# A change to a kernel

A Trainium2 kernel in raw Bass. Each change is traced through the code before it is run; then its result is given, and at the end why.

## The inputs

The reference program's inputs, by name, type and shape:

~~~text
L0_attn_x: float32 [8, 2048, 512]
L0_attn_A: float32 [64, 64]
L0_attn_dt_A: float32 []
L0_attn_B_w: float32 [64, 512]
L0_attn_B_b: float32 [64]
L0_attn_C_w: float32 [64, 512]
L0_attn_C_b: float32 [64]
L0_attn_D_w: float32 [512, 64]
L0_attn_D_b: float32 [512]
L0_attn_conv_w: float32 [512, 1, 3]
L0_attn_conv_b: float32 [512]
L0_attn_gate_w: float32 [1024, 512]
L0_attn_gate_b: float32 [1024]
L0_attn_ln_in_g: float32 [512]
L0_attn_ln_in_b: float32 [512]
L0_attn_ln_st_g: float32 [64]
L0_attn_ln_st_b: float32 [64]
L0_ffn_W: float32 [512, 512]
L0_ffn_b: float32 [512]
L0_ffn_V_r: float32 [512, 32]
L0_ffn_C: float32 [512, 32]
~~~

## The kernel

This version passes the check below. Parts that the changes do not touch are left out, as marked.

~~~python
from contextlib import ExitStack
import numpy as np
import concourse.bass as bass
from concourse import mybir
ALU = mybir.AluOpType
ACT = mybir.ActivationFunctionType
F32 = mybir.dt.float32
I32 = mybir.dt.int32
AX_X = mybir.AxisListType.X
P = 128
B = 8
T = 2048
H = 512
S = 64
R = 32
KH = H // P
CT = 64
NC = T // CT
TOK = B * CT
# ... lines 20 to 26 stand in the diff
QT = CT // NQ
PAIRS = CT // 2
CR, CE, CD, CM, CM2, SLOT = 0, 1, 2, 2 + S, 2 + 2 * S, 2 + 3 * S
OUT = [f"out{j}" for j in range(NJ)]
D_IN = [f"d_in{q}" for q in range(NQ)]
W_IN = [f"w_in{q}" for q in range(NQ)]
VEC = ["ln_g", "ln_b", "conv_w0", "conv_w1", "conv_w2", "conv_b", "gate_b", "in_gate_b", "ffn_b"]
SMALL = {"A": (0, S), "AT": (S, S), "st_g": (2 * S, 1), "st_b": (2 * S + 1, 1), "C_b": (2 * S + 2, 1),
         "dt": (2 * S + 3, 1), "pow": (2 * S + 4, SQUARINGS), "inv": (2 * S + 4 + SQUARINGS, SQUARINGS)}
SMALL_W = 2 * S + 4 + 2 * SQUARINGS
# ... lines 37 to 41 left out
PE_Z = (0, 0, 3, 3)
PE_FFN = (1, 2, 4, 5) + tuple(range(6, 18))
# ... lines 44 to 48 left out
PE_B = range(40, 44)
PE_GATE = range(44, 60)
PE_D = (46, 50, 54, 58)
PE_C = range(60, 64)
V_CONV = (3, 4, 5, 6, 7, 8, 9, 10, 11, 12, 13, 14, 17, 18, 19, 20)
V_YS = (15, 16)
V_SG = (21, 22, 23, 24, 25, 26, 27, 28)
V_XG = (29, 30, 33, 34, 37, 38, 41, 42)
# ... lines 57 to 64 stand in the diff
PE_O_LAST = (52, 54, 61)
V_YS_LAST = (46, 49, 56)
# ... lines 67 to 80 stand in the diff
            return ctx.enter_context(nc.sbuf_tensor(name, shape, dt))
        def sem(name):
            return ctx.enter_context(nc.semaphore(name))
        ident = sb("ident", [P, P])
        gateT = sb("gateT", [P, KH, 2 * H])
        WT = sb("WT", [P, KH, H])
        BT = sb("BT", [P, KH, P])
        CwT = sb("CwT", [P, KH, P])
        DT = sb("DT", [P, H])
        vec = sb("vec", [P, len(VEC), KH])
        small = sb("small", [S, SMALL_W])
        Bb = sb("Bb", [1, S])
        ones = sb("ones", [1, P])
# ... lines 94 to 96 left out
        absrow = sb("absrow", [S, 8])
        mask = sb("mask", [S, SQUARINGS])
        pick = sb("pick", [S, SQUARINGS])
        AC = sb("AC", [S, S])
        MT = sb("MT", [S, S])
        Dcat = sb("Dcat", [P, 3 * S])
        Mscan = sb("Mscan", [P, 2, 2 * S])
        vT = sb("vT", [S, B])
        st_b_wide = sb("st_b_wide", [S, P])
# ... lines 106 to 113 left out
        y = sb("y", [P, KH, B, CT + 2])
# ... lines 115 to 121 left out
        dtok = sb("dtok", [P, NQ, 3 * S])
        dw = sb("dw", [32, CT, SLOT])
        wtok = sb("wtok", [P, NQ, CD + S])
        wr = sb("wr", [P, NQ, P])
# ... lines 126 to 132 left out
        q = sb("q", [B, 1])
        banks = [ctx.enter_context(nc.psum_tensor(f"bank{n}", [P, TOK], F32)) for n in range(8)]
        scanP = banks[0]
        tbank = {}
        for n, (what, k, _) in enumerate(T_USERS):
            tbank[what, k] = banks[1 + n % 2]
        mbank = {(what, k): banks[{"a": 3, "b": 4, "c": 7, "d": 5, "e": 6}[bank]] for what, k, _, bank in M_USERS}
        cbank = [mbank["conv", k] for k in range(KH)]
# ... lines 141 to 147 stand in the diff
            ffn_mm silu_done gate_mm gates_done g_done
            wr_done wrfill sn_done ys_done ssm_mm sg_done ofill o_done
            last_x last_wr last_wT last_sn last_ys last_ssm last_sg last_o last_add last_out""".split() + OUT + D_IN + W_IN
        s = {n: sem(n) for n in names}
        vcol = {n: i for i, n in enumerate(VEC)}
        def v_(name, k):
            return vec[:, vcol[name], k:k + 1]
        def sm(name):
            a, w = SMALL[name]
            return small[:, a:a + w]
# ... lines 158 to 177 left out
        def wait_for(eng, name, per, n, k):
            v = n * per + k
            if isinstance(v, int) and v <= 0:
                return
            eng.wait_ge(s[name], v)
# ... lines 183 to 188 left out
        def hold(eng):
            eng.sem_inc(s["held"], 1)
        def wait_bank(eng, users, what, k, i, middle):
            n = [u[:2] for u in users].index((what, k))
            bank_of = tbank if users is T_USERS else mbank
            back, at = 0, n
            while back < 4:
                at -= 1
                if at < 0:
                    at, back = len(users) - 1, back + 1
                same = bank_of[users[at][:2]] is bank_of[what, k]
                parts = parts_of(i if middle else i - back, middle)
                here = users[at][2] in parts or (parts == "z" and users[at][0] == "z")
                if same and here:
                    wait_for(eng, *released(users[at][:2], i - back))
                    return
        def load_ends(eng, b):
            p0 = CT * (b % BJ)
            ends = x[b, :, :].rearrange("(m r) h -> m r h", r=CT)[:, 0:CT:CT - 1, :]
            eng.dma_start(xc[p0:p0 + CT, b // BJ, :], ends).then_inc(s["halo_in"], 16)
        def quarter(a, q):
            return a.rearrange("p (b q t) -> p q b t", b=B, q=NQ)[:, q]
# ... lines 211 to 213 left out
        last_w = [banks[5 + q % 2] for q in range(NQ)]
        last_ssm = [banks[4 + 3 * (q % 2)] for q in range(NQ)]
        last_o = [banks[1 + q % 2] for q in range(NQ)]
        block = ctx.enter_context(nc.Block())
        @block.sync
        def _(sp):
            def load_x(dst, c, name):
                for b in range(B):
                    p0 = CT * (b % BJ)
                    sp.dma_start(dst[p0:p0 + CT, b // BJ, :], x[b, bass.ds(c * CT, CT), :]).then_inc(s[name], 16)
            for dst, src in [(small[:], small_d), (ident[:], ident_d), (vec[:], vec_d), (Bb[:], Bb_d)]:
                sp.dma_start(dst, src).then_inc(s["consts"], 16)
            for b in range(B // 2, B):
                load_ends(sp, b)
            for b in range(B // 2, B):
                p0 = CT * (b % BJ)
                sp.dma_start(xa[p0:p0 + CT, b // BJ, :], x[b, 0:CT, :]).then_inc(s["xa_in"], 16)
            by_rows = lambda a: a.rearrange("(k p) n -> p k n", p=P)
            sp.wait_ge(s["dve_cleared"], 1)
            sp.dma_start(BT[:, :, 0:S], by_rows(BT_d)).then_inc(s["bt_in"], 16)
            sp.dma_start(WT[:], by_rows(WT_d)).then_inc(s["weights_in"], 16)
            sp.dma_start(gateT[:], by_rows(gateT_d)).then_inc(s["gate_in"], 16)
            for dst, src in [(CwT[:, :, 0:S], by_rows(CwT_d)), (DT[0:WIDE, :], DT_d)]:
                sp.dma_start(dst, src).then_inc(s["gate_in"], 16)
            def send_d(c, q):
                if isinstance(c, int) and c == 0:
                    sp.wait_ge(s["pool_cleared"], 3)
# ... lines 241 to 244 left out
                wait_for(sp, "w_ready", CT, c, 2 if q == NQ - 1 else QT * (q + 1) + 2 - CT)
                sp.dma_start(dw[0:B, QT * q:QT * q + QT, CD:SLOT],
                             dtok[:, q, :]).then_inc(s[D_IN[q]], 16)
            def send_w(c, q):
                wait_for(sp, "r_ready", CT, c, QT * q + QT)
                hold(sp)
                wait_for(sp, "wr_done", NQ, c, 0)
                sp.dma_start(wtok[:, q, :],
                             dw[0:B, QT * q:QT * q + QT, 0:CD + S]).then_inc(s[W_IN[q]], 16)
            def prefetch_xa(c):
                wait_for(sp, "xn_done", NJ, c, 0)
                hold(sp)
                load_x(xa, c, "xa_in")
            def reload_x(c):
# ... lines 259 to 262 left out
                load_x(xc, c, "xc_in")
            def send_out(c, j):
                wait_for(sp, "o_done", NJ, c, j + 1)
                hold(sp)
                for h in range(BJ):
                    sp.dma_start(out[BJ * j + h, bass.ds(c * CT, CT), :],
                                 o[CT * h:CT * h + CT, j, :]).then_inc(s[OUT[j]], 16)
            def load_last_x():
                wait_for(sp, "xn_done", NJ, LAST, NJ)
                hold(sp)
                for q in range(NQ):
                    sp.dma_start(xa[:, q, :], x[:, CT * LAST + QT * q:CT * LAST + QT * (q + 1), :]
                                 ).then_inc(s["last_x"], 16)
            def send_last(q):
                wait_for(sp, "last_add", 2, q, 2)
                hold(sp)
                sp.dma_start(out[:, CT * LAST + QT * q:CT * LAST + QT * (q + 1), :], z[:, q, :]
                             ).then_inc(s["last_out"], 16)
            prefetch_xa(1)
            for q in range(NQ - 1):
                send_d(0, q)
            def iteration(i, parts, middle):
                if "C" in parts:
                    send_w(i - 1, NQ - 1)
                    reload_x(i - 1)
                if "F" in parts:
                    send_d(i, NQ - 1)
# ... lines 290 to 301 left out
                if "A" in parts:
                    for q in range(NQ - 1):
# ... lines 304 to 317 left out
            sp.wait_ge(s["last_out"], 16 * NQ)
        @block.gpsimd
        def _(pool):
            nc.gpsimd.memset(minus_half[:], -0.5).then_inc(s["pool_cleared"], 1)
            nc.gpsimd.memset(dw[:, :, CD:CM], 0.0).then_inc(s["pool_cleared"], 1)
            pool.wait_ge(s["pool_cleared"], 2)
            nc.gpsimd.memset(dw[0:B, CT - 1, CR:CR + 1], -1.0)
            nc.gpsimd.memset(dw[0:B, :, CE:CE + 1], (S * EPS) ** 0.5).then_inc(s["pool_cleared"], 1)
            pool.wait_ge(s["dve_cleared"], 1)
            def step(i, t):
                wait_for(pool, "q_ready", CT, i, t + 1)
                nc.gpsimd.tensor_tensor(dw[0:B, t, CR:CR + 1], q[:], minus_half[0:B, 0:1],
                                        ALU.pow).then_inc(s["r_ready"], 1)
            def ln_op(n, k):
# ... lines 332 to 349 left out
                first = [
                    lambda: g.tensor_scalar(nm, m0, scale[0], None, ALU.mult),
                    lambda: g.tensor_scalar(both, var, scale[1] * (1.0 + EPS), EPS * EPS, ALU.mult, ALU.add),
                    lambda: g.tensor_scalar(a, var, scale[1], EPS, ALU.mult, ALU.add),
                ]
                whole = lambda a, b: g.tensor_tensor(b, a, minus_half[:], ALU.pow)
                ins = (first + [
                    lambda: whole(both, rr),
                    lambda: g.tensor_tensor(bz, nm, rr, ALU.mult),
                    lambda: whole(a, r1),
                    lambda: g.tensor_tensor(bx, nm, r1, ALU.mult),
                ] if n < 3 else first + [
# ... lines 362 to 365 left out
                    lambda: g.tensor_tensor(bz, nm, rr, ALU.mult),
# ... lines 367 to 370 left out
                    lambda: g.tensor_tensor(bx, nm, r1, ALU.mult),
# ... lines 372 to 376 left out
            def iteration(i, parts):
                for t in range(CT):
# ... lines 379 to 391 left out
        def _(act):
# ... lines 393 to 406 left out
            def row_means(n):
                wait_for(act, "xa_in", 16 * B, n, 0)
# ... lines 409 to 420 left out
            def make_y(c, k):
                wait_for(act, "zfill", KH, c + 1, k + 1)
                wait_for(act, "xnorm_done", KH, c - 1, k + 1)
                a_(y[:, k, :, 1:CT + 1], tbank["z", k][:].rearrange("p (b t) -> p b t", b=B),
                   ACT.Identity, bias=v_("ln_b", k), scale=v_("ln_g", k)).then_inc(s["y_done"], 1)
            def copy_halo(c):
                wait_for(act, "xnorm_done", KH, c, 0)
                nc.scalar.copy(y[:, :, :, 0:CT + 2:CT + 1],
                               halo[:, :, :, bass.ds(2 * c, 2, 3)]
                               ).then_inc(s["halo_y"], 1)
            def centre_tap(c, k):
# ... lines 432 to 438 left out
                a_(cbank[k][:].rearrange("p (b t) -> p b t", b=B), y[:, k, :, 1:CT + 1],
                   ACT.Identity, bias=v_("conv_b", k), scale=v_("conv_w1", k)).then_inc(s["t1_done"], 1)
# ... lines 441 to 449 left out
            def copy_c(c, p):
                wait_for(act, "c_mm", 1, c, 1)
                wait_for(act, "ys_done", 1, c - 1, 0)
                a_(cT[p][:], mbank["c", 0][0:S, :], ACT.Identity, bias=sm("C_b"), scale=0.5).then_inc(s["cT_done"], 1)
            def copy_dT(c):
                wait_for(act, "b_mm", 1, c, 1)
                a_(dT[:].rearrange("p (q b t) -> p b q t", q=NQ, b=B),
                   mbank["b", 0][:].rearrange("p (b q t) -> p b q t", q=NQ, b=B),
# ... lines 458 to 474 left out
            def state_normalise(c):
                wait_for(act, "wrfill", 1, c, 0)
                for q in range(NQ):
# ... lines 478 to 480 left out
            def state_affine(c):
                wait_for(act, "wrfill", 1, c, 1)
                bank = tbank["wr", 0][0:S, :]
                a_(bank, bank, ACT.Identity, bias=sm("st_b"), scale=sm("st_g")).then_inc(s["sn_done"], 1)
            for dst, src in [(VT[:], VT_d), (CrT[:], CrT_d)]:
                act.dma_start(dst, src).then_inc(s["vc_in"], 16)
            for b in range(B // 2):
                load_ends(act, b)
            for b in range(B // 2):
                p0 = CT * (b % BJ)
                act.dma_start(xa[p0:p0 + CT, b // BJ, :], x[b, 0:CT, :]).then_inc(s["xa_in"], 16)
# ... lines 492 to 498 stand in the diff
                act.wait_ge(s["zfill"], k + 1)
                a_(halo[:, k, :, 1:2 * NC + 1], hbank[k][:].rearrange("p (b m) -> p b m", b=B), ACT.Identity,
                   bias=v_("ln_b", k), scale=v_("ln_g", k)).then_inc(s["y_done"], 1)
            def first_taps(c):
                for k in range(2):
                    make_y(c, k)
                for k in range(2):
                    centre_tap(c, k)
            act.wait_ge(s["halo_zeroed"], KH)
            act.wait_ge(s["y_done"], KH)
            copy_halo(0)
            act.wait_ge(s["wprime_done"], KH)
            for k in range(KH):
                make_y(0, k)
                centre_tap(0, k)
            normalise_x(0, range(NJ))
            input_gate(0, 0)
            copy_xnT(0, 0)
            copy_xnT(0, 1)
            input_gate(0, 1)
            input_gate(0, 2)
# ... lines 520 to 526 stand in the diff
            normalise_z(2)
            copy_c(0, 0)
            def iteration(i, p, parts):
                A, F, C = ("A" in parts), ("F" in parts), ("C" in parts)
                if A:
                    copy_halo(i + 1)
                    first_taps(i + 1)
                    make_y(i + 1, 2)
# ... lines 535 to 586 left out
            for q in range(NQ):
# ... lines 588 to 594 left out
                a_(bank, bank, ACT.Identity, bias=sm("st_b"), scale=sm("st_g")).then_inc(s["last_sn"], 1)
        @block.vector
        def _(dve):
            done = [0]
            def link(ins):
                done[0] += 1
                ins.then_inc(s["dve_setup"], 1)
                dve.wait_ge(s["dve_setup"], done[0])
            V = nc.vector
            V.memset(ones[:], 1.0)
            V.memset(wT[:], 0.0)
            V.memset(Mscan[:], 0.0)
            V.memset(Dcat[:], 0.0)
# ... lines 608 to 613 left out
            V.memset(st_b_wide[:], 1.0).then_inc(s["dve_cleared"], 1)
            for k in range(KH):
                V.memset(halo[:, k, :, 0:2 * NC + 2:2 * NC + 1], 0.0).then_inc(s["halo_zeroed"], 1)
            dve.wait_ge(s["consts"], 16 * 4)
            dve.wait_ge(s["dve_cleared"], 1)
            V.memset(ys[S:WIDE, :], 0.5)
            def half_stats(n, src, j, h):
                if j == 0 and h == 0:
                    wait_for(dve, "mv_done", NJ, n, 0)
                V.bn_stats(stats[:, j, h, :], src[:, j, H // 2 * h:H // 2 * (h + 1)]).then_inc(s["stats_done"], 1)
            def bn_stats(n, j, h):
                if j == 0 and h == 0:
                    wait_for(dve, "xa_in", 16 * B, n, 0)
                half_stats(n, xa, j, h)
            def aggregate(n):
                wait_for(dve, "stats_done", 2 * NJ, n, 2 * NJ)
                wait_ln(dve, n - 1, 3)
                hold(dve)
                for j in range(NJ):
                    V.bn_aggr(mv[:, j, :], stats[:, j, :, :].rearrange("p h e -> p (h e)")).then_inc(s["mv_done"], 1)
            TH, HH = TOK // 2, H // 2
            def left_tap(c, k, h):
# ... lines 636 to 641 left out
                V.scalar_tensor_tensor(out=bank, in0=y[:, k, rows, 0:CT], scalar=v_("conv_w0", k), in1=bank,
                                       op0=ALU.mult, op1=ALU.add).then_inc(s["conv_half"], 1)
            def right_tap(c, k, h, p):
# ... lines 645 to 647 left out
                ins = V.scalar_tensor_tensor(out=xnorm[p][:, k, TH * h:TH * (h + 1)].rearrange("p (b t) -> p b t", b=B // 2),
                                             in0=y[:, k, rows, 2:CT + 2], scalar=v_("conv_w2", k), in1=bank,
                                             op0=ALU.mult, op1=ALU.add)
                if h:
                    ins.then_inc(s["xnorm_done"], 1)
            def gated_x(c, m, h, p):
# ... lines 654 to 658 left out
                part = slice(TH * h, TH * (h + 1))
                ins = V.scalar_tensor_tensor(out=xg[:, m, part], in0=(mbank["ig", m] if c else ibank[m])[:, part], scalar=1.0,
                                             in1=xnorm[p][:, m, part], op0=ALU.add, op1=ALU.mult)
                if h:
                    ins.then_inc(s["xg_done"], 1)
            def gated_silu(c, m, h, p):
# ... lines 665 to 667 left out
                part = slice(TH * h, TH * (h + 1))
                ins = V.scalar_tensor_tensor(out=G[p][:, m, part], in0=mbank["gate", m][:, part], scalar=1.0,
                                             in1=G[p][:, m, part], op0=ALU.add, op1=ALU.mult)
                if h:
                    ins.then_inc(s["g_done"], 1)
            def state_times_c(c, h, p):
# ... lines 674 to 678 left out
                by_time = lambda a: a.rearrange("p (b q t) -> p b q t", b=B, q=NQ)[:, rows]
                ins = V.tensor_tensor(by_time(ys[0:S, :]),
                                      tbank["wr", 0][0:S, :].rearrange("p (q b t) -> p b q t", b=B, q=NQ)[:, rows],
                                      by_time(cT[p][:]), ALU.mult)
                if h:
                    ins.then_inc(s["ys_done"], 1)
            def gated_ssm(c, m, h, p):
# ... lines 686 to 690 left out
                part = slice(TH * h, TH * (h + 1))
                ins = V.tensor_tensor(sgT[:, m, part], mbank["ssm", m][:, part], G[p][:, m, part], ALU.mult)
                if h:
                    ins.then_inc(s["sg_done"], 1)
            def add_x(c, j, h):
# ... lines 696 to 698 left out
                if j == 0 and h == 0:
                    wait_for(dve, "xc_in", 16 * B, c, 16 * B)
                part = slice(HH * h, HH * (h + 1))
                ins = V.tensor_tensor(o[:, j, part], tbank["o", j][:, part], xc[:, j, part], ALU.add)
                if h:
                    ins.then_inc(s["o_done"], 1)
            def last_states(q):
# ... lines 706 to 709 left out
                V.tensor_tensor(of_rows(ys[0:S, P * q:P * (q + 1)]), of_rows(last_w[q][0:S, 0:P]),
                                quarter(cT[last_p][:], q), ALU.mult).then_inc(s["last_ys"], 1)
            def last_gated(q, h):
# ... lines 713 to 717 left out
                for m in range(2 * h, 2 * h + 2):
                    ins = V.tensor_tensor(of_rows(xg[:, m, P * q:P * (q + 1)]),
                                          of_rows(last_ssm[q][:, P * m:P * (m + 1)]),
                                          quarter(G[last_p][:, m, :], q), ALU.mult)
                ins.then_inc(s["last_sg"], 1)
            def last_sum(q, h):
                if h == 0:
                    wait_for(dve, "last_o", 1, q, 1)
                    if q == 0:
                        dve.wait_ge(s["last_x"], 16 * NQ)
                        wait_for(dve, "xfill", KH, LAST, KH)
                part = slice(HH * h, HH * (h + 1))
                V.tensor_tensor(z[:, q, part], last_o[q][:, part], xa[:, q, part], ALU.add).then_inc(s["last_add"], 1)
            def square_sum(i, t):
                wait_for(dve, "w_ready", CT, i, t + 1)
                w_eps = dw[0:B, t, CE:CD + S]
                V.scalar_tensor_tensor(out=wq[:], in0=w_eps, scalar=1.0 / S, in1=w_eps, op0=ALU.mult, op1=ALU.mult,
                                       accum_out=q[:]).then_inc(s["q_ready"], 1)
            def even_step(i, t):
                before = (t - 1) % CT
                r = dw[0:B, before, CR:CR + 1]
                if i == 0 and t == 0:
                    wait_for(dve, D_IN[0], 16, i, 16)
                wait_for(dve, "r_ready", CT, i, t)
                wait_for(dve, "a_ready", PAIRS, i, t // 2)
                V.scalar_tensor_tensor(out=dw[0:B, t, CD:CM], in0=dw[0:B, before, CM:CM2], scalar=r,
                                       in1=dw[0:B, t, CD:CM], op0=ALU.mult, op1=ALU.add).then_inc(s["w_ready"], 1)
                square_sum(i, t)
                wait_for(dve, "p_ready", PAIRS, i, t // 2 + 1)
                V.scalar_tensor_tensor(out=dw[0:B, t, CM:SLOT], in0=scanP[0:B, 0:2 * S], scalar=r,
                                       in1=dw[0:B, t, CM:SLOT], op0=ALU.mult, op1=ALU.add
                                       ).then_inc(s["rest_ready"], 1)
            def odd_step(i, t):
                before = t - 1
                wait_for(dve, "r_ready", CT, i, t)
                wait_for(dve, "rest_ready", PAIRS, i, t // 2 + 1)
                r = dw[0:B, before, CR:CR + 1]
                V.scalar_tensor_tensor(out=dw[0:B, t, CD:CM], in0=dw[0:B, before, CM:CM2], scalar=r,
# ... lines 756 to 776 stand in the diff
            link(V.tensor_reduce(absrow[0:1, 1:2], scanP[0:1, 0:S], AX_X, ALU.max))
            dve.wait_ge(s["pe_setup"], 2)
            link(V.tensor_copy(absrow[:, 2:3], scanP[0:S, 0:1]))
            link(V.tensor_scalar(mask[:], sm("pow"), absrow[:, 2:3], None, ALU.is_lt))
            link(V.tensor_scalar(pick[:], mask[:], -1.0, 1.0, ALU.mult, ALU.add))
            link(V.tensor_tensor(pick[:], pick[:], sm("inv"), ALU.add))
            link(V.tensor_reduce(absrow[:, 3:4], pick[:], AX_X, ALU.min))
            link(V.tensor_scalar(absrow[:, 4:5], absrow[:, 3:4], 1.0, None, ALU.min))
            link(V.tensor_scalar(As[:].rearrange("p a b -> p (a b)"), As[:].rearrange("p a b -> p (a b)"),
                                 absrow[:, 4:5], None, ALU.mult))
            link(V.tensor_copy(XX[:, 0, :], ident[0:S, 0:S]))
            V.tensor_copy(Dcat[0:S, 0:S], ident[0:S, 0:S])
            assert done[0] == SETUP_SERIES
            for n in range(TERMS, 0, -1):
                dve.wait_ge(s["pe_setup"], 3 + TERMS - n)
                link(V.scalar_tensor_tensor(out=XX[:, 0, :], in0=scanP[0:S, 0:S], scalar=1.0 / n,
                                            in1=ident[0:S, 0:S], op0=ALU.mult, op1=ALU.add))
                for first, stage, src in ((0, 0, xc), (NJ, 1, xa)):
                    piece = TERMS - n - first
                    if piece == 0:
                        dve.wait_ge(*((s["xa_in"], 16 * B) if stage else (s["halo_in"], 16 * B)))
                    if piece in range(NJ):
                        half_stats(stage, src, piece, 0)
# ... lines 800 to 805 stand in the diff
                dve.wait_ge(s["pe_setup"], 4 + TERMS + n)
                link(V.copy_predicated(XX[:].rearrange("p a b -> p (a b)"),
                                       mask[:, n:n + 1].bitcast(I32).to_broadcast([S, 2 * S]),
                                       scanP[0:S, 0:2 * S]))
                if n < 3:
                    if n == 0:
                        dve.wait_ge(s["bt_in"], 16)
                        ins = V.tensor_reduce(btmp[:], BT[:, :, 0:S], AX_X, ALU.add)
                    else:
                        dve.wait_ge(s["bt_steps"], n)
                        if n == 1:
                            ins = V.tensor_scalar(btmp[:], btmp[:], -0.5 / S, None, ALU.mult)
                        else:
                            ins = V.scalar_tensor_tensor(out=BT[:, :, 0:S], in0=BT[:, :, 0:S], scalar=0.5,
                                                         in1=btmp[:].unsqueeze(2).to_broadcast([P, KH, S]),
                                                         op0=ALU.mult, op1=ALU.add)
                    ins.then_inc(s["bt_steps"], 1)
                if n in DVE_WPRIME:
                    k = DVE_WPRIME.index(n)
                    dve.wait_ge(s["weights_in"], 16)
                    dve.wait_ge(s["wprime_mm"], k + 1)
                    V.tensor_tensor(WT[:, k, :], WT[:, k, :], wbank[k][:], ALU.add).then_inc(s["wprime_done"], 1)
                if n in DVE_CONV:
                    for h in range(2):
                        left_tap(0, DVE_CONV.index(n), h)
# ... lines 831 to 839 stand in the diff
            link(V.tensor_reduce(absrow[:, 5:6], XX[:, 0, :], AX_X, ALU.add))
            link(V.tensor_scalar(absrow[:, 6:7], absrow[:, 5:6], -1.0 / S, None, ALU.mult))
            link(V.tensor_scalar(AC[:], XX[:, 0, :], absrow[:, 6:7], None, ALU.add))
            link(V.tensor_scalar(Dcat[0:S, S:2 * S], AC[:], sm("st_g"), None, ALU.mult))
            assert done[0] == SETUP_M
# ... lines 845 to 874 stand in the diff
                                right_tap(i + 1, k, part - 2, 1 - p)
                        if t in V_XG:
                            gated_x(i + 1, *divmod(V_XG.index(t), 2), 1 - p)
                    if F:
                        if t in gate_at:
                            gated_silu(i, *divmod(gate_at.index(t), 2), p)
                    if C:
                        if t in V_YS:
                            state_times_c(i - 1, V_YS.index(t), 1 - p)
                        if t in V_SG:
                            gated_ssm(i - 1, *divmod(V_SG.index(t), 2), 1 - p)
                        if t in V_ADD:
                            add_x(i - 1, *divmod(V_ADD.index(t), 2))
                    if i == LAST:
                        if t in V_YS_LAST:
                            last_states(V_YS_LAST.index(t))
                        if t in V_SG_LAST:
                            last_gated(*divmod(V_SG_LAST.index(t), 2))
                        if t in V_ADD_LAST:
                            last_sum(*divmod(V_ADD_LAST.index(t), 2))
# ... lines 895 to 906 left out
        def _(pe):
            mm = nc.tensor.matmul
            tp = nc.tensor.transpose
            def fill_z(c, k, i, middle):
                wait_for(pe, "z_done", NJ, c + 1, NJ)
                wait_bank(pe, T_USERS, "z", k, i, middle)
                for j in range(NJ):
                    ins = tp(tbank["z", k][:, P * j:P * j + P], z[:, j, P * k:P * k + P], ident[:])
                ins.then_inc(s["zfill"], 1)
            def fill_x(c, k, i, middle):
                wait_for(pe, "xn_done", NJ, c, NJ)
                wait_bank(pe, T_USERS, "x", k, i, middle)
                for j in range(NJ):
                    ins = tp(tbank["x", k][:, P * j:P * j + P], z[:, j, P * k:P * k + P], ident[:])
                ins.then_inc(s["xfill"], 1)
            def fill_w(c, j, i, middle):
                if j == 0:
                    wait_for(pe, "wr_done", NQ, c, NQ)
                    wait_bank(pe, T_USERS, "wr", 0, i, middle)
                    hold(pe)
                ins = tp(tbank["wr", 0][:, P * j:P * j + P], wr[:, j, :], ident[:])
                if j == NJ - 1:
                    ins.then_inc(s["wrfill"], 1)
            def fill_o(c, j, m, i, middle):
# ... lines 931 to 933 left out
                ins = tp(tbank["o", j][:, P * m:P * m + P], sgT[:, m, P * j:P * j + P], ident[:])
                if m == KH - 1:
                    ins.then_inc(s["ofill"], 1)
            def fill_d(c, q, i, middle):
                if q == 0:
                    wait_for(pe, "dT_done", 1, c, 1)
                if q % 2 == 0:
                    wait_bank(pe, T_USERS, "d", q // 2, i, middle)
                    hold(pe)
                ins = mm(tbank["d", q // 2][:, 3 * S * (q % 2):3 * S * (q % 2 + 1)],
                         dT[:, P * q:P * q + P], Dcat[:],
                         start=True, stop=True)
                if q % 2:
                    ins.then_inc(s["dfill"], 1)
            def ffn(c, m, k, i, middle):
# ... lines 949 to 951 left out
                ins = mm(mbank["ffn", m][:], WT[:, k, P * m:P * m + P], xnT[:, k, :],
# ... lines 953 to 955 left out
            def gate(c, m, k, p, i, middle):
                if k == 0:
                    wait_bank(pe, M_USERS, "gate", m, i, middle)
                ins = mm(mbank["gate", m][:], gateT[:, k, P * m:P * m + P], xnorm[p][:, k, :],
# ... lines 960 to 962 left out
            def in_gate(c, m, k, p, i, middle):
                if c == 0:
                    pe.wait_ge(s["xnorm_done"], k + 1)
                elif k == 0:
                    wait_for(pe, "xnorm_done", KH, c, KH)
                    wait_bank(pe, M_USERS, "ig", m, i, middle)
                ins = mm((mbank["ig", m] if c else ibank[m])[:], gateT[:, k, H + P * m:H + P * m + P], xnorm[p][:, k, :],
                         start=(k == 0), stop=(k == KH - 1))
                if k == KH - 1:
                    ins.then_inc(s["ig_mm"], 1)
            def b_proj(c, k, i, middle):
# ... lines 974 to 976 left out
                ins = mm(mbank["b", 0][:], BT[:, k, :], xg[:, k, :], start=(k == 0), stop=(k == KH - 1))
                if k == KH - 1:
                    ins.then_inc(s["b_mm"], 1)
            def c_proj(c, k, p, i, middle):
                if k == 0:
                    wait_bank(pe, M_USERS, "c", 0, i, middle)
                ins = mm(mbank["c", 0][:], CwT[:, k, :], xnorm[p][:, k, :],
# ... lines 984 to 986 left out
            def ssm(c, m, i, middle):
# ... lines 988 to 990 left out
                mm(mbank["ssm", m][:], DT[:, P * m:P * m + P], ys[:],
                   start=True, stop=True).then_inc(s["ssm_mm"], 1)
            def last_fill_w(q):
# ... lines 994 to 999 left out
                tp(last_w[q][:, 0:P], wr[:, q, :], ident[:]).then_inc(s["last_wT"], 1)
            def last_mm(q):
# ... lines 1002 to 1007 left out
                for m in range(KH):
                    ins = mm(last_ssm[q][:, P * m:P * (m + 1)], DT[:, P * m:P * (m + 1)], ys[:, P * q:P * (q + 1)],
                             start=True, stop=True)
                ins.then_inc(s["last_ssm"], 1)
            def last_fill_o(q):
# ... lines 1013 to 1017 left out
                for m in range(KH):
                    ins = tp(last_o[q][:, P * m:P * (m + 1)], xg[:, m, P * q:P * (q + 1)], ident[:])
                ins.then_inc(s["last_o"], 1)
            def look_ahead(i, u):
                wait_for(pe, "wT_ready", PAIRS, i, u + 1)
                hold(pe)
                mm(scanP[0:WIDE, 0:2 * S], wT[:, 0:WIDE], Mscan[:, 0, :], start=True, stop=False)
                mm(scanP[0:WIDE, 0:2 * S], wT[:, 32:32 + WIDE], Mscan[:, 1, :], start=False, stop=True
                   ).then_inc(s["p_ready"], 1)
            def fill_halo(k):
                pe.wait_ge(s["z_done"], NJ)
                if k == 3:
                    pe.wait_ge(s["wprime_done"], 1)
                for j in range(NJ):
# ... lines 1032 to 1045 stand in the diff
                   ).then_inc(s["pe_setup"], 1)
            pe.wait_ge(s["dve_setup"], SETUP_SERIES + TERMS)
            tp(scanP[0:S, 0:S], XX[:, 0, :], ident[0:S, 0:S]).then_inc(s["pe_setup"], 1)
            for n in range(SQUARINGS):
                pe.wait_ge(s["dve_setup"], SETUP_SERIES + TERMS + 1 + n)
                mm(scanP[0:S, 0:S], XX[:, 1, :], XX[:, 0, :], start=True, stop=True)
                mm(scanP[0:S, S:2 * S], XX[:, 0, :], XX[:, 1, :], start=True, stop=True
                   ).then_inc(s["pe_setup"], 1)
                for k in range(KH):
                    if PE_HALO[k] == n:
                        fill_halo(k)
                    if PE_Z0[k] == n:
                        fill_z(0, k, -1, False)
                if n == PE_IG0[0]:
                    pe.wait_ge(s["wprime_done"], KH)
                    pe.wait_ge(s["gate_in"], 16 * 3)
                for piece, at in enumerate(PE_IG0):
                    if at == n:
                        in_gate(0, *IG0[piece], 0, -1, False)
# ... lines 1065 to 1094 stand in the diff
            def iteration(i, p, parts, middle):
                A, F, C = ("A" in parts), ("F" in parts), ("C" in parts)
                gate_at = PE_GATE if A else PE_GATE_LAST
                for t in range(CT):
                    if F:
                        if t > 0 and t % 2 == 0:
                            look_ahead(i, t // 2 - 1)
                        if t == 0 and (middle or i > 0):
                            look_ahead(i - 1, PAIRS - 1)
                        if t in PE_FFN:
                            ffn(i, *divmod(PE_FFN.index(t), KH), i, middle)
                    if C:
                        if t in PE_W:
                            fill_w(i - 1, PE_W.index(t), i, middle)
                        if t in PE_SSM:
# ... lines 1110 to 1116 stand in the diff
                    if F and t in gate_at:
                        m, k = divmod(gate_at.index(t), KH)
                        gate(i, m, k, p, i, middle)
                    if i == LAST:
                        if t in PE_W_LAST:
                            last_fill_w(PE_W_LAST.index(t))
                        if t in PE_SSM_LAST:
                            last_mm(PE_SSM_LAST.index(t))
                        if t in PE_O_LAST:
                            last_fill_o(PE_O_LAST.index(t))
                    if C and t in PE_O:
                        fill_o(i - 1, *divmod(PE_O.index(t), KH), i, middle)
                    if A:
                        if t in PE_IG:
                            in_gate(i + 1, *divmod(PE_IG.index(t), KH), 1 - p, i, middle)
                        if t in PE_B:
                            b_proj(i + 1, PE_B.index(t), i, middle)
                        if t in PE_D:
                            fill_d(i + 1, PE_D.index(t), i, middle)
                        if t in PE_C:
                            c_proj(i + 1, PE_C.index(t), 1 - p, i, middle)
            iteration(0, 0, "ASF", False)
            iteration(1, 1, "ASFC", False)
            for i in range(2, NC - 2):
                iteration(i, i % 2, "ASFC", True)
            iteration(NC - 2, 0, "AFC", False)
            iteration(NC - 1, 1, "FC", False)
            last_fill_w(3)
            last_mm(3)
            last_fill_o(3)
LN_OPS = 13
# ... lines 1148 to 1155 stand in the diff
def kernel(**inputs):
    import concourse.bacc as _bacc
    from concourse.bass_utils import run_bass_kernel_spmd as _run
    a = {k: np.asarray(v) for k, v in inputs.items()}
    at = {k[len("L0_attn_"):]: v for k, v in a.items() if k.startswith("L0_attn_")}
    blocks = lambda v: v.reshape(KH, P).T
    conv = at["conv_w"].reshape(H, 3)
    parts = {"ln_g": at["ln_in_g"], "ln_b": at["ln_in_b"], "conv_w0": conv[:, 0], "conv_w1": conv[:, 1],
             "conv_w2": conv[:, 2], "conv_b": at["conv_b"], "gate_b": at["gate_b"][:H],
             "in_gate_b": at["gate_b"][H:], "ffn_b": a["L0_ffn_b"]}
    vec = np.stack([blocks(parts[n]) for n in VEC], axis=1)
    powers = np.float32(2.0) ** np.arange(SQUARINGS, dtype=np.float32)
    halves = np.float32(0.5) ** np.arange(1, SQUARINGS + 1, dtype=np.float32)
    small = np.concatenate([
        at["A"], at["A"].T, at["ln_st_g"][:, None], at["ln_st_b"][:, None], at["C_b"][:, None],
        np.broadcast_to(at["dt_A"].reshape(1, 1), (S, 1)),
        np.broadcast_to(powers, (S, SQUARINGS)), np.broadcast_to(halves, (S, SQUARINGS))], axis=1)
    arrays = {
        "x": at["x"], "ident": np.eye(P, dtype=np.float32), "gateT": at["gate_w"].T, "WT": a["L0_ffn_W"].T,
        "VT": a["L0_ffn_V_r"].T, "CrT": a["L0_ffn_C"].T, "BT": at["B_w"].T, "CwT": at["C_w"].T,
        "DT": np.concatenate([at["D_w"].T, at["D_b"][None, :]]), "vec": vec, "small": small, "Bb": at["B_b"].reshape(1, S),
    }
    nc = _bacc.Bacc("TRN2", target_bir_lowering=False, num_devices=1)
    held, args = {}, []
    for name, v in arrays.items():
        v = np.ascontiguousarray(v)
        held[f"in_{name}"] = v
        args.append(nc.dram_tensor(f"in_{name}", v.shape, mybir.dt.from_np(v.dtype), kind="ExternalInput").ap())
    out = nc.dram_tensor("out_0", (B, T, H), F32, kind="ExternalOutput").ap()
    build(nc, *args, out)
    r = _run(nc, [held], core_ids=[0])
    return r.results[0]["out_0"]
~~~

## The check

Each version is built for the chip and then run in the instruction-level simulator with its race detector on. The run must end, and the outputs must be finite and agree with the reference within bounds. A version can fail by a data race, a semaphore race, a deadlock, NaN or inf, wrong values, a read of memory that it has not written, or a refusal by the build. The simulator fills memory that was never written with NaN and refuses most reads of bytes that still belong to an earlier tile. The race detector takes semaphore waits and drains, with what follows from them, as order. Queue order serves between TensorE's matmuls and transposes, except in the row-tile case below; on another engine it does not order a compute instruction's write after an earlier compute instruction's read, whatever the distance. It also counts as data races, when nothing orders them, two engines on one PSUM bank and 32-partition quadrant, reads included; two matmuls from different row tiles of one tiling mode into one bank and quadrant; and two Pool instructions in which different Q7 cores both read or both write the same 16 partitions, the cores being counted from each operand's start partition. A wait on an engine's compute instruction covers its earlier compute instructions. Most reads of SBUF or PSUM bytes last written under another tensor's name are refused, padding included.

## Change 1, to the kernel above

~~~diff
--- before.py
+++ after.py
@@ -20,7 +20,7 @@
 NJ = TOK // P
 BJ = B // NJ
 EPS = 1e-5
-SQUARINGS = 20
+SQUARINGS = 18
 WIDE = S + 1
 TERMS = 12
 NQ = 4
@@ -57,8 +57,10 @@
 V_ADD = (35, 36, 39, 40, 43, 44, 47, 48)
 V_G = (49, 50, 53, 54, 57, 58, 61, 62)
 POOL_LN = range(33, 46)
-PE_GATE_LAST = range(25, 41)
-V_G_LAST = (30, 31, 34, 37, 38, 41, 42, 45)
+PE_Z_FIRST = (3, 3, 6, 6)
+V_CONV_FIRST = range(7, 23)
+PE_GATE_LAST = (21, 24, 25, 26) + tuple(range(29, 41))
+V_G_LAST = (29, 30, 34, 37, 38, 41, 42, 45)
 LAST = NC - 1
 PE_W_LAST = (42, 43, 53)
 PE_SSM_LAST = (48, 50, 57)
@@ -67,14 +69,15 @@
 V_SG_LAST = (50, 51, 52, 53, 59, 60)
 V_ADD_LAST = (54, 55, 57, 58, 62, 63)
 PE_HALO = (0, 1, 2, 3)
-PE_Z0 = (4, 6, 8, 10)
+PE_Z0 = (4, 5, 6, 7)
 DVE_WPRIME = (0, 1, 2, 3)
-DVE_CONV = (8, 10, 12, 14)
+DVE_CONV = (6, 8, 10, 12)
 IG0 = tuple((m, k) for k in range(KH) for m in range(3)) + tuple((3, k) for k in range(KH))
-PE_IG0 = (10, 11, 12, 12, 13, 14, 14, 15, 16, 16, 17, 18, 18, 19, 20, 20)
-PE_X0 = (17, 17, 19, 19)
-DVE_XG0 = (18, 19)
-DVE_STATS2 = (17, 18, 19)
+PE_IG0 = (8, 9, 9, 10, 10, 11, 12, 12, 13, 14, 14, 15, 15, 16, 16, 17)
+PE_X0 = (13, 13, 15, 15)
+DVE_XG0 = (16, 17)
+DVE_STATS2 = (15, 16, 17, 17)
+DVE_VEC = (8, 9, 10, 11)
 def build(nc, x, ident_d, gateT_d, WT_d, VT_d, CrT_d, BT_d, CwT_d, DT_d, vec_d, small_d, Bb_d, out):
     with ExitStack() as ctx:
         def sb(name, shape, dt=F32):
@@ -141,7 +144,7 @@
         wbank = [banks[3 + k] for k in range(KH)]
         hbank = [banks[n] for n in (7, 1, 2, 3)]
         ibank = [banks[n] for n in (3, 4, 7, 5)]
-        names = """held consts bt_in gate_in vc_in weights_in halo_in xa_in xc_in dve_cleared pool_cleared pe_setup dve_setup halo_zeroed wprime_mm wprime_done bt_steps
+        names = """held consts vec_ready bt_in gate_in vc_in weights_in halo_in xa_in xc_in dve_cleared pool_cleared pe_setup dve_setup halo_zeroed wprime_mm wprime_done bt_steps
             p_ready r_ready w_ready q_ready wT_ready rest_ready a_ready
             stats_done mv_done mean_done var_done ln_done z_done zfill y_done halo_y t1_done conv_half xnorm_done xn_done xfill xnT_done
             ig_mm igs_done xg_done b_mm dT_done dfill dtok_done c_mm cT_done
@@ -492,7 +495,7 @@
             act.wait_ge(s["dve_cleared"], 1)
             a_(xg[0:1, 0, 0:1], ones[0:1, 0:1], ACT.Silu)
             act.wait_ge(s["consts"], 16 * 4)
-            act.wait_ge(s["dve_setup"], SETUP_VEC)
+            act.wait_ge(s["vec_ready"], VEC_OPS)
             normalise_z(0, xc, o)
             normalise_z(1)
             for k in range(KH):
@@ -520,7 +523,7 @@
             copy_xnT(0, 2)
             copy_xnT(0, 3)
             input_gate(0, 3)
-            act.wait_ge(s["dve_setup"], SETUP_M + 1)
+            act.wait_ge(s["dve_setup"], SETUP_M + 2)
             copy_dT(0)
             copy_dtok(0, 0)
             copy_dtok(0, 1)
@@ -756,21 +759,27 @@
                                        in1=dw[0:B, t, CD:CM], op0=ALU.mult, op1=ALU.add).then_inc(s["w_ready"], 1)
                 square_sum(i, t)
                 V.transpose(wT[0:32, 0:S], dw[:, t, CD:CM]).then_inc(s["wT_ready"], 1)
-                V.scalar_tensor_tensor(out=dw[0:B, t, CM:CM2], in0=dw[0:B, before, CM2:SLOT], scalar=r,
-                                       in1=dw[0:B, t, CM:CM2], op0=ALU.mult, op1=ALU.add).then_inc(s["a_ready"], 1)
                 if t % QT == QT - 1:
                     of, q = divmod(i * NQ + t // QT + 1, NQ)
                     if of < NC:
                         wait_for(dve, D_IN[q], 16, of, 16)
-            link(V.tensor_scalar(st_b_wide[:], st_b_wide[:], sm("st_b"), None, ALU.mult))
-            link(V.tensor_reduce(absrow[0:1, 7:8], Bb[:], AX_X, ALU.add))
-            link(V.tensor_scalar(absrow[0:1, 7:8], absrow[0:1, 7:8], -1.0 / S, None, ALU.mult))
-            link(V.tensor_scalar(Bb[:], Bb[:], absrow[0:1, 7:8], None, ALU.add))
-            link(V.tensor_scalar(vec[:, vcol["conv_w1"], :], vec[:, vcol["conv_w1"], :], 1.0, None, ALU.add))
+                V.scalar_tensor_tensor(out=dw[0:B, t, CM:CM2], in0=dw[0:B, before, CM2:SLOT], scalar=r,
+                                       in1=dw[0:B, t, CM:CM2], op0=ALU.mult, op1=ALU.add).then_inc(s["a_ready"], 1)
             gates = slice(vcol["gate_b"], vcol["in_gate_b"] + 1)
-            link(V.tensor_scalar(vec[:, gates, :], vec[:, gates, :], 0.5, None, ALU.mult))
-            link(V.tensor_scalar(sm("C_b"), sm("C_b"), 0.5, None, ALU.mult))
-            assert done[0] == SETUP_VEC
+            row = absrow[0:1, 7:8]
+            vec_ops = [
+                lambda: V.tensor_scalar(vec[:, vcol["conv_w1"], :], vec[:, vcol["conv_w1"], :], 1.0, None, ALU.add),
+                lambda: V.tensor_reduce(row, Bb[:], AX_X, ALU.add),
+                lambda: V.tensor_scalar(vec[:, gates, :], vec[:, gates, :], 0.5, None, ALU.mult),
+                lambda: V.tensor_scalar(row, row, -1.0 / S, None, ALU.mult),
+                lambda: V.tensor_scalar(sm("C_b"), sm("C_b"), 0.5, None, ALU.mult),
+                lambda: V.tensor_scalar(Bb[:], Bb[:], row, None, ALU.add),
+                lambda: V.tensor_scalar(st_b_wide[:], st_b_wide[:], sm("st_b"), None, ALU.mult),
+            ]
+            assert len(vec_ops) == VEC_OPS
+            def vec_op(k):
+                wait_for(dve, "vec_ready", 1, k, 0)
+                vec_ops[k]().then_inc(s["vec_ready"], 1)
             link(V.tensor_scalar(As[:].rearrange("p a b -> p (a b)"), small[:, 0:2 * S], sm("dt"), None, ALU.mult))
             link(V.tensor_reduce(absrow[:, 0:1], As[:, 0, :], AX_X, ALU.add, apply_absolute_value=True))
             dve.wait_ge(s["pe_setup"], 1)
@@ -800,6 +809,9 @@
                         half_stats(stage, src, piece, 1)
                     if piece == NJ:
                         aggregate(stage)
+                for k in range(VEC_OPS):
+                    if DVE_VEC[k // 2] == TERMS - n:
+                        vec_op(k)
             dve.wait_ge(s["pe_setup"], 3 + TERMS)
             link(V.tensor_copy(XX[:, 1, :], scanP[0:S, 0:S]))
             for n in range(SQUARINGS):
@@ -831,9 +843,12 @@
                 if n - 1 in DVE_CONV:
                     for h in range(2):
                         right_tap(0, DVE_CONV.index(n - 1), h, 0)
-                if n in DVE_STATS2:
-                    bn_stats(2, DVE_STATS2.index(n), 0)
-                    bn_stats(2, DVE_STATS2.index(n), 1)
+                for j in range(NJ):
+                    if DVE_STATS2[j] == n:
+                        for h in range(2):
+                            bn_stats(2, j, h)
+                if n == DVE_STATS2[-1]:
+                    aggregate(2)
                 if n in DVE_XG0:
                     for h in range(2):
                         gated_x(0, DVE_XG0.index(n), h, 0)
@@ -845,30 +860,28 @@
             for h in range(2):
                 gated_x(0, 2, h, 0)
             dve.wait_ge(s["pe_setup"], SQ_END + 1)
+            link(V.tensor_copy(MT[:], scanP[0:S, S:2 * S]))
             link(V.tensor_copy(dbias[0:S, :], scanP[0:S, 0:1]))
-            link(V.tensor_copy(MT[:], scanP[0:S, S:2 * S]))
-            link(V.tensor_copy(vT[:], scanP[0:S, 2 * S:2 * S + B]))
-            dve.wait_ge(s["pool_cleared"], 3)
-            link(V.tensor_copy(dw[0:B, CT - 1, CM:CM2], scanP[0:B, 3 * S:4 * S]))
             for h in range(2):
                 gated_x(0, 3, h, 0)
             dve.wait_ge(s["pe_setup"], SQ_END + 2)
             link(V.tensor_copy(Dcat[0:S, 2 * S:], scanP[0:S, 4 * S:5 * S]))
             dve.wait_ge(s["pe_setup"], SQ_END + 3)
+            link(V.tensor_copy(vT[:], scanP[0:S, 2 * S:2 * S + B]))
+            dve.wait_ge(s["pool_cleared"], 3)
+            link(V.tensor_copy(dw[0:B, CT - 1, CM:CM2], scanP[0:B, 3 * S:4 * S]))
             link(V.tensor_copy(Mscan[0:32, :, :], scanP[0:32, 4 * S:8 * S].rearrange("p (h e) -> p h e", h=2)))
             assert done[0] == SETUP_END
-            for h in range(2):
-                bn_stats(2, NJ - 1, h)
-            aggregate(2)
             def iteration(i, p, parts):
                 A, F, C = ("A" in parts), ("F" in parts), ("C" in parts)
                 gate_at = V_G if A else V_G_LAST
+                conv_at = V_CONV if i else V_CONV_FIRST
                 for t in range(CT):
                     if F:
                         (odd_step if t % 2 else even_step)(i, t)
                     if A:
-                        if t in V_CONV:
-                            k, part = divmod(V_CONV.index(t), 4)
+                        if t in conv_at:
+                            k, part = divmod(conv_at.index(t), 4)
                             if part < 2:
                                 left_tap(i + 1, k, part)
                             else:
@@ -1032,14 +1045,18 @@
                     ins = tp(hbank[k][:, P * j:P * j + P], o[:, j, P * k:P * k + P], ident[:])
                 ins.then_inc(s["zfill"], 1)
             pe.wait_ge(s["vc_in"], 16 * 2)
-            for k in range(KH):
+            def low_rank(k):
                 mm(wbank[k][:], VT[:, P * k:P * k + P], CrT[:], start=True, stop=True).then_inc(s["wprime_mm"], 1)
+            for k in range(2):
+                low_rank(k)
             pe.wait_ge(s["consts"], 16 * 4)
-            pe.wait_ge(s["dve_setup"], SETUP_VEC + 2)
+            pe.wait_ge(s["dve_setup"], 2)
             tp(scanP[0:1, 0:S], absrow[:, 0:1], ident[0:S, 0:S]).then_inc(s["pe_setup"], 1)
-            pe.wait_ge(s["dve_setup"], SETUP_VEC + 3)
+            pe.wait_ge(s["dve_setup"], 3)
             mm(scanP[0:S, 0:1], ones[0:1, 0:S], absrow[0:1, 1:2], start=True, stop=True
                ).then_inc(s["pe_setup"], 1)
+            for k in range(2, KH):
+                low_rank(k)
             for n in range(TERMS):
                 pe.wait_ge(s["dve_setup"], SETUP_SERIES + n)
                 mm(scanP[0:S, 0:S], As[:, 1, :], XX[:, 0, :], start=True, stop=True
@@ -1065,30 +1082,29 @@
                 for k in range(KH):
                     if PE_X0[k] == n:
                         fill_x(0, k, -1, False)
-            for piece, at in enumerate(PE_IG0):
-                if at == SQUARINGS:
-                    in_gate(0, *IG0[piece], 0, -1, False)
             pe.wait_ge(s["dve_setup"], SETUP_M)
             M = Dcat[0:S, S:2 * S]
+            pe.wait_ge(s["vec_ready"], VEC_OPS)
+            tp(scanP[0:S, S:2 * S], M, ident[0:S, 0:S])
             mm(scanP[0:S, 0:1], AC[:], sm("st_b"), start=True, stop=False)
-            mm(scanP[0:S, 0:1], Bb[:], ones[0:1, 0:1], start=False, stop=True)
-            tp(scanP[0:S, S:2 * S], M, ident[0:S, 0:S])
-            mm(scanP[0:S, 2 * S:2 * S + B], AC[:], st_b_wide[:, 0:B], start=True, stop=True)
-            mm(scanP[0:B, 3 * S:4 * S], st_b_wide[:, 0:B], AC[:], start=True, stop=True).then_inc(s["pe_setup"], 1)
+            mm(scanP[0:S, 0:1], Bb[:], ones[0:1, 0:1], start=False, stop=True).then_inc(s["pe_setup"], 1)
             pe.wait_ge(s["bt_steps"], 3)
             b_proj(0, 0, -1, False)
-            pe.wait_ge(s["dve_setup"], SETUP_M + 4)
+            pe.wait_ge(s["dve_setup"], SETUP_M + 2)
             mm(scanP[0:S, 4 * S:5 * S], MT[:], M, start=True, stop=True).then_inc(s["pe_setup"], 1)
             for k in range(1, KH):
                 b_proj(0, k, -1, False)
-            pe.wait_ge(s["dve_setup"], SETUP_M + 5)
-            mm(scanP[0:B, 0:2 * S], vT[:], Dcat[0:S, S:], start=True, stop=True).then_inc(s["p_ready"], 1)
+            pe.wait_ge(s["dve_setup"], SETUP_M + 3)
+            for q in range(NQ):
+                fill_d(0, q, -1, False)
+            mm(scanP[0:S, 2 * S:2 * S + B], AC[:], st_b_wide[:, 0:B], start=True, stop=True)
+            mm(scanP[0:B, 3 * S:4 * S], st_b_wide[:, 0:B], AC[:], start=True, stop=True)
             for h in range(2):
                 ins = mm(scanP[0:32, 4 * S + 2 * S * h:6 * S + 2 * S * h], MT[:, 32 * h:32 * h + 32], Dcat[0:S, S:3 * S],
                          start=True, stop=True)
             ins.then_inc(s["pe_setup"], 1)
-            for q in range(NQ):
-                fill_d(0, q, -1, False)
+            pe.wait_ge(s["dve_setup"], SETUP_END)
+            mm(scanP[0:B, 0:2 * S], vT[:], Dcat[0:S, S:], start=True, stop=True).then_inc(s["p_ready"], 1)
             pe.wait_ge(s["dve_setup"], SETUP_END)
             for k in range(KH):
                 c_proj(0, k, 0, -1, False)
@@ -1110,7 +1126,7 @@
                             ssm(i - 1, PE_SSM.index(t), i, middle)
                     if A:
                         for k in range(KH):
-                            if PE_Z[k] == t:
+                            if (PE_Z if i else PE_Z_FIRST)[k] == t:
                                 fill_z(i + 1, k, i, middle)
                             if PE_X[k] == t:
                                 fill_x(i + 1, k, i, middle)
@@ -1148,8 +1164,8 @@
 LN_Z = 8
 SETUP_LN = 7
 SETUP_LN_Z = 5
-SETUP_VEC = 7
-SETUP_SERIES = SETUP_VEC + 11
+VEC_OPS = 7
+SETUP_SERIES = 11
 SETUP_M = SETUP_SERIES + TERMS + 1 + SQUARINGS + 4
 SETUP_END = SETUP_M + 6
 SQ_END = 3 + TERMS + SQUARINGS
~~~

### Trace

1. Hunks, in order.
- `SQUARINGS` 20 to 18: widths of `small`, `mask`, `pick`; `SETUP_M`, `SQ_END`.
- New `PE_Z_FIRST`, `V_CONV_FIRST`; `PE_GATE_LAST`, `V_G_LAST` retimed.
- Setup slots `PE_Z0`, `DVE_CONV`, `PE_IG0`, `PE_X0`, `DVE_XG0`, `DVE_STATS2` moved; new `DVE_VEC`.
- New semaphore `vec_ready`.
- ACT waits `vec_ready` 7 instead of `dve_setup` 7.
- ACT waits `SETUP_M + 2` before `copy_dT(0)`.
- `odd_step`: the `D_IN` wait moves above the `a_ready` op; seven linked ops become `vec_ops`.
- `vec_op` calls placed in the series loop.
- `bn_stats(2, ...)` and `aggregate(2)` move into the squaring loop.
- DVE tail: `MT`, `dbias`, `vT`, `dw`, `Mscan` copies from `scanP` (bank 0) reordered.
- DVE `conv_at` for iteration 0.
- PE: `low_rank` split; waits 2 and 3.
- PE tail: `scanP` matmuls reordered, `fill_d(0)` earlier, `p_ready` matmul later.
- `PE_Z_FIRST` used in iteration 0.
- `SETUP_SERIES` = 11.

2. Counts. Links before the assert: `As`, `absrow[:,0:1]`, then the reduce, copy, mask, pick, pick, reduce, min, `As`, `XX` = 11, matching `SETUP_SERIES`. `SETUP_M` = 11+12+1+18+4 = 46, `SETUP_END` = 52, `SQ_END` = 33. Tail links: `MT` 47, `dbias` 48, `Dcat` 49, `vT` 50, `dw` 51, `Mscan` 52. The assert holds. PE increments after 33: 34 (bias matmul), 35 (`MT` times `M`), 36 (last `h` matmul). Three waits, three increments.

3. Bank 0 in the tail. PE writes `tp` and two matmuls after `dve_setup` 46, which covers the last `copy_predicated`. DVE reads after `pe_setup` 34. PE waits 48 before writing columns 4S:5S, covering both reads. DVE reads after 35, link 49; PE waits 49 before its four next bank-0 matmuls. DVE reads after 36, links 50 to 52; PE waits 52 before the `p_ready` matmul. The bank alternates strictly. The `start=True` of the bias group follows the transpose and clears bits only; the Trainium skill, PSUM — Partial Sum Buffer, states that the data stay readable, and no `start=True` falls between the two matmuls of the group.

4. Operands of the tail. `fill_d(0)` reads all of `Dcat`, whose last third is link 49; PE waits 49 first. `vT` is link 50, read after 52. `dbias` is link 48 and ACT waits 48. `dw[0:B, CT-1, CM:CM2]` is linked before `even_step(0,0)`. Cycle question: `fill_d` waits `dT_done`, now before `pe_setup` 36. `copy_dT(0)` needs link 48 and `b_mm`, which needs `gated_x(0,3)`, issued by DVE before its wait on 35. None depends on 36, so no cycle forms there.

5. `vec_ops`. `TERMS - n` = 8 gives k=0,1; 9 gives 2,3; 10 gives 4,5; 11 gives 6. All seven run, each waiting for `vec_ready` k. The `row` chain k=1,3,5 is ordered by those waits. `row` is column 7 of `absrow`, touched by no other printed line. `st_b_wide` was set under `dve_cleared`. PE reads `Bb` and `st_b_wide` after `vec_ready` 7; ACT reads `vec` and `C_b` after the same wait. DVE reads `conv_w0` and `conv_w2`, unmodified columns. In that loop `aggregate(1)` falls at `TERMS - n` = 8 and waits `wait_ln(dve, 0, 3)`. ACT's `normalise_z(0)` now comes later, but the Pool's ln ops hang on statistics; their waits are left out. `row_means` is not among the printed ACT setup calls before stage 2.

6. `low_rank(2)`, `low_rank(3)` write banks 5 and 6 after the setup matmuls; `wprime_mm` still counts 1 to 4 in k order, and DVE waits k+1. `fill_halo(0)` waits `z_done` 4, from ACT after `vec_ready` 7, which DVE finishes before squaring 0. Clean.

7. Squaring-loop cycle check. PE squaring n waits for DVE's copy n-1, so DVE work at index n-2 or earlier must not need PE work at n. `fill_z(0,k)` at 4..7; `left_tap` k at 6,8,10,12, `right_tap` at 7,9,11,13. `in_gate` needs `xnorm_done` k+1: k=0 from slot 8 (DVE 7), k=1 from 10 (DVE 9), k=2 from 12 (DVE 11), k=3 at 14 (DVE 13). DVE's index 7 work follows copy 7 and needs only PE's n=4 work, so PE at 8 proceeds. Pieces for m=3 sit at 15,16,16,17, all below 18, so the removed trailing loop drops nothing. `ibank[3]` is bank 5; its m=3 writes come after `xnorm_done` 4 was awaited at 14. `ibank[0..2]` against `cbank` depends on `M_USERS`, left out; `IG0` keeps its order and each piece keeps its wait.

8. `fill_x(0)` at 13 waits `xn_done`; ACT reaches `normalise_x(0)` after `centre_tap(0,3)`, needing `fill_z(0,3)` at 7 and at most `xnorm_done` from DVE 11 or 13, reachable. ACT order: `input_gate(0,0)` needs piece 9 (slot 14), then `copy_xnT(0,0)`. `fill_x(0,2)` at 15 waits for that copy through `wait_bank`, and slot 14 precedes it. `gated_x(0,0)` at 16 follows.

9. `bn_stats(2,0,0)` at 15 waits `xa_in` 256, from `prefetch_xa(1)` after `xn_done` 4, available by 13. `stats_done` totals 24 before `aggregate(2)` at 17: j=0,1,2,3 at 15,16,17,17, in order. `aggregate(2)` waits `wait_ln(dve,1,3)`, long past. It runs once, since n equals 17 once.

10. `odd_step`. The `a_ready` op writes `dw[t, CM:CM2]`, in the current quarter, already awaited. Can the earlier `D_IN` wait block? `send_d` shows a wait on `w_ready`: for q=0 of chunk c+1, count 64(c+1)-46; for q=3, 64c+2; for q=1, 64c-30. All are met before t=63, 47, 15. It does not wait on `a_ready` in the printed lines; lines 241 to 244 are left out. The overwrite of an earlier quarter is covered by later `w_ready` increments on DVE.

11. Iteration 0. `fill_z(1)` at 3,3,6,6 waits `z_done` 12; taps at 7..22, then `V_XG` from 29. `look_ahead` at t=8 follows the fills, and DVE at 7 needs fills at 3 only; k=2 at 15 needs t=6. Slots are later than the steady ones or equal, with unchanged waits.

12. Last iteration. `PE_GATE_LAST` has 4+12 = 16 entries. m=0 ends at 26, m=1 at 32, m=2 at 36, m=3 at 40; DVE `gated_silu` at 29/30, 34/37, 38/41, 42/45. Gate m=0 opens at t=21, with `wait_bank` walking back through `M_USERS` for its bank. If the prior user were released by DVE work at t of 22 or later, DVE step 22 needs `look_ahead` at t=22 and could stall; `gated_ssm` m=0 releases at 22. `PE_SSM` and `M_USERS` are left out, so this cannot be settled. A race is possible only if list order and issue order part.

13. Values. `powers` and `halves` follow `SQUARINGS`; the scaling covers norms up to 2^17, and unneeded squarings are masked. Results are unchanged for ordinary `dt·A`.

14. No printed line shows a fault. The riskiest new accesses are the bank-0 reorder, closed by `pe.wait_ge(s["dve_setup"], SETUP_M + 3)` and `SETUP_END`, and the gate at t=21, resting on `wait_bank(pe, M_USERS, "gate", m, i, middle)` with unseen tables. The residual risks rank as a race, then a deadlock. The forecast is a pass.

Verdict before the run: it passes the check (chance of passing: 66 in 100).

### Result

The version passed the check.

## Why change 1 passed

A near version failed with a data race:

~~~text
PsumBankConflict: PSUM bank conflict (core 0): PE WRITE(bank0) and the earlier DVE READ(bank0) both use PSUM bank 0, partitions 0-31, and nothing orders them: the earlier instruction is DVE instruction #137 and engine PE is only synchronized with DVE instructions through #136.
Prior Instruction I-12110 : DVE TensorCopy wait:S[dve_setup]>=47 out=[dt.float32@dbias_set:[[1, 64], [1, 1]]] in=[dt.float32@bank0_set:[[512, 64], [1, 1]]]  update:S[dve_setup]++1
[cut]
~~~

From that version to this one:

~~~diff
--- before.py
+++ after.py
@@ -1091,5 +1091,5 @@
             pe.wait_ge(s["bt_steps"], 3)
             b_proj(0, 0, -1, False)
-            pe.wait_ge(s["dve_setup"], SETUP_M + 1)
+            pe.wait_ge(s["dve_setup"], SETUP_M + 2)
             mm(scanP[0:S, 4 * S:5 * S], MT[:], M, start=True, stop=True).then_inc(s["pe_setup"], 1)
             for k in range(1, KH):
@@ -1104,5 +1104,5 @@
                          start=True, stop=True)
             ins.then_inc(s["pe_setup"], 1)
-            pe.wait_ge(s["dve_setup"], SETUP_M + 4)
+            pe.wait_ge(s["dve_setup"], SETUP_END)
             mm(scanP[0:B, 0:2 * S], vT[:], Dcat[0:S, S:], start=True, stop=True).then_inc(s["p_ready"], 1)
             pe.wait_ge(s["dve_setup"], SETUP_END)
~~~

The riskiest place is the reordered setup tail, where PE and DVE take turns on `scanP`, which is `banks[0]`. The tail links count `MT` 47, `dbias` 48, `Dcat` 49, `vT` 50, `dw` 51, `Mscan` 52, with `SETUP_M` = 46.

The near version let `mm(scanP[0:S, 4 * S:5 * S], MT[:], M, ...)` go after `SETUP_M + 1` = 47. That covers the `MT` operand but not the `dbias` copy. The message names that copy: a TensorCopy into `dbias_set` from `bank0_set`, waiting on `dve_setup` 47. It reads column 0 and the matmul writes columns 256 to 319; the PE instruction is cut from the message, but it is likely this matmul. The rule comes from the Trainium skill, PSUM — Partial Sum Buffer: two engines on one bank and quadrant collide even at different columns. The message agrees. `pe.wait_ge(s["dve_setup"], SETUP_M + 2)` waits for 48 and closes it.

The second hunk is the same kind of fix. `SETUP_M + 4` = 50 covers `vT` but not the bank-0 reads of links 51 and 52; `SETUP_END` = 52 does. That conflict alone is not run. The pass settles nothing about the chip.

The trace in hindsight. Step 3 decided it: "PE waits 48 before writing columns 4S:5S, covering both reads", and 52 before the `p_ready` matmul. Step 14 named `SETUP_M + 3` and `SETUP_END` but not `SETUP_M + 2`, the line the near run blames.

Step 13 is false in "covers norms up to 2^17": the smallest `inv` entry is 0.5^18, so 18 squarings cover norms up to 2^18. Step 1 overstates one move: `bn_stats(2, ...)` for j = 0 to 2 already stood in the squaring loop, and only j = 3 and `aggregate(2)` move into it.

Steps 5, 7, 8, 10, 11 and 12 rested on left-out lines (`M_USERS`, `T_USERS`, `PE_SSM`, `PE_X`, the Pool ln waits, part of `send_d`). The pass settles, in the simulator, step 12's gate at t=21 and step 7's `ibank` against `cbank` doubt.

To carry over. When setup matmuls and DVE copies on one PSUM bank are reordered, renumber the counted semaphore and check that each PE write waits for the last DVE read of that bank and quadrant, not only for the copy that produces its SBUF operand; disjoint columns do not separate them.
